# A change to a kernel

A Trainium2 kernel in raw Bass. Each change is traced through the code before it is run; then its result is given, and at the end why.

## The inputs

From the reference program:

~~~python
kernel_name = 'mk_hybrid_d1_jaxref_r8_52f1ac'
~~~

The reference program's inputs, by name, type and shape:

~~~text
L0_attn_a_x: float32 [1, 2048, 256]
L0_attn_a_Wq: float32 [256, 256]
L0_attn_a_bq: float32 [256]
L0_attn_a_Wk: float32 [64, 256]
L0_attn_a_bk: float32 [64]
L0_attn_a_Wv: float32 [64, 256]
L0_attn_a_bv: float32 [64]
L0_attn_a_Wo: float32 [256, 256]
L0_attn_a_bo: float32 [256]
L0_attn_b_Wq: float32 [256, 256]
L0_attn_b_Wk: float32 [256, 256]
L0_attn_b_Wv: float32 [256, 256]
L0_attn_b_Wo: float32 [256, 256]
L0_ffn_gate_W_packed: int32 [2048, 128]
L0_ffn_gate_scales: float32 [2048, 8]
L0_ffn_up_W_packed: int32 [2048, 128]
L0_ffn_up_scales: float32 [2048, 8]
L0_ffn_down_W_packed: int32 [256, 1024]
L0_ffn_down_scales: float32 [256, 64]
~~~

## The kernel

This version passes the check below. Parts that the changes do not touch are left out, as marked.

~~~python
from contextlib import ExitStack
import numpy as np
import concourse.bass as bass
from concourse import mybir
F32 = mybir.dt.float32
F32R = mybir.dt.float32r
I32 = mybir.dt.int32
BF16 = mybir.dt.bfloat16
ALU = mybir.AluOpType
ACT = mybir.ActivationFunctionType
AX = mybir.AxisListType
P = 128
S = 2048
D = 256
NB = S // P
KC = D // P
TW = 512
NT = S // TW
BT = TW // P
HD = 16
NHEAD = 16
GH = 4
NG = NHEAD // GH
QROWS = 3 * HD
HALF = 64
MAXROW = HALF - 1
MASKED = -1.0e30
F = 2048
# ... lines 29 to 32 left out
VC = 32
WCH = 6 * P
class Tools:
    phases = 0
    whole = None
# ... lines 38 to 40 left out
        self.at = Tools.phases
    def sb(self, name, shape, dt=F32):
        return self.ctx.enter_context(self.nc.sbuf_tensor(f"{name}_{self.at}", shape, dt))
    def ps(self, name, shape, dt=F32):
        return self.ctx.enter_context(self.nc.psum_tensor(f"{name}_{self.at}", shape, dt))
    def sem(self, name):
        return Tools.whole.enter_context(self.nc.semaphore(f"{name}_{self.at}"))
ONE = 1
def start_from_one(eng, sems):
    for sem in sems:
        eng.sem_inc(sem, ONE)
def hold(eng, per, sem, value):
    eng.wait_ge(sem, ONE + value)
# ... lines 54 to 59 left out
class Carve:
    def __init__(self, plain, rounded):
        self.regions, self.at = {False: plain, True: rounded}, {False: 0, True: 0}
    def take(self, shape, dt=F32):
        n, kind = 1, dt == F32R
        for d in shape:
            n *= d
        part = self.regions[kind][:, self.at[kind]:self.at[kind] + n]
        self.at[kind] += n
        if dt == I32:
            part = part.bitcast(dt)
        names = "abcd"[:len(shape)]
        sizes = {k: d for k, d in zip(names, shape)}
        return part if len(shape) == 1 else part.rearrange(f"p ({' '.join(names)}) -> p {' '.join(names)}", **sizes)
class Dequant:
    def __init__(self, t, carve, io, per):
        self.io, self.per = io, per
# ... lines 77 to 80 left out
        self.wv, self.wt = (carve.take((2 * NI,)) for _ in range(2))
        self.st = [carve.take((2, WCH), F32R) for _ in range(2)]
        self.s_ld = [t.sem(f"s_dq_ld{i}") for i in range(2)]
        self.s_st = [t.sem(f"s_dq_st{i}") for i in range(2)]
        self.s_x, self.s_c, self.s_wv, self.s_hl = (t.sem(n) for n in ("s_dq_x", "s_dq_c", "s_dq_wv", "s_dq_hl"))
# ... lines 86 to 102 left out
    def transpose(self, pe, j, part, out):
        pe.wait_ge(self.s_wv, j + 1)
        for c in range(3):
            at = (3 * part + c) * P
            last = pe.transpose(out[:, c * P:(c + 1) * P], self.wv[:, at:at + P], self.per["ident"][:, :])
        return last
# ... lines 109 to 111 left out
    def values(self, pool, s_f, count):
        flat = lambda x: x[:, :, :].rearrange("p n k -> p (n k)")
        r1, r2, mf, sf = self.r1[:, :], self.r2[:, :], self.mf[:, :], self.sf[:, :]
        CH = 8
        for j in range(NF):
            n, b = j, j % 2
            done = [0]
            def step(op):
                op.then_inc(self.s_c, 1)
                done[0] += 1
                pool.wait_ge(self.s_c, n * CH + done[0])
            pool.wait_ge(self.s_x, n + 1)
            if n + 2 < NF:
                self.load(pool, n + 2)
            pool.tensor_copy(mf, flat(self.mg)).then_inc(self.s_c, 1)
            done[0] += 1
            pool.tensor_scalar(r1, flat(self.mg), 4.0, -16.0, ALU.max, ALU.add).then_inc(self.s_c, 1)
            done[0] += 1
            pool.tensor_scalar(r2, flat(self.mg), 6.0, 2.0, ALU.max, ALU.mult).then_inc(self.s_c, 1)
            done[0] += 1
            step(pool.tensor_scalar(sf, flat(self.sg), -1.0, 0.5, ALU.mult, ALU.add))
            step(pool.tensor_tensor(r1, r1, r2, ALU.add))
            step(pool.tensor_tensor(mf, mf, r1, ALU.add))
            step(pool.tensor_tensor(mf, mf, sf, ALU.mult))
            sc = self.per["scales"][:, bass.ds(n, 1), :].rearrange("p o s -> p (o s)")
            pool.tensor_tensor(self.wv[:, :].rearrange("p (s n) -> p s n", n=BLK),
                               self.mf[:, :].rearrange("p (s n) -> p s n", n=BLK),
                               sc.unsqueeze(2).to_broadcast([P, 24, BLK]), ALU.mult).then_inc(self.s_wv, 1)
            pool.wait_ge(s_f, count(j))
            if j >= 2:
                pool.wait_ge(self.s_st[b], 16 * (j // 2))
            pool.tensor_copy(self.st[b][:, 0, :], self.wt[:, :]).then_inc(self.s_c, 1)
            pool.wait_ge(self.s_c, (n + 1) * CH)
            pool.tensor_tensor(self.st[b][:, 1, :], self.wt[:, :], self.st[b][:, 0, :].bitcast(F32),
                               ALU.subtract).then_inc(self.s_hl, 1)
            pool.wait_ge(self.s_hl, n + 1)
            pool.dma_start(self.per["w_scr"][bass.ds(n, 1), :, :].rearrange("o p n -> p (o n)"),
                           self.st[b][:, :, :].bitcast(F32).rearrange("p a n -> p (a n)")).then_inc(self.s_st[b], 16)
        for b in range(2):
            pool.wait_ge(self.s_st[b], 16 * NF // 2)
class NormT:
    def __init__(self, nc, t, per, slots):
        self.nc, self.per, self.slots = nc, per, slots
# ... lines 155 to 159 left out
        self.s_c, self.s_xn, self.s_t, self.s_h, self.s_l = (t.sem(n) for n in ("ln_c", "ln_xn", "ln_t", "ln_h", "ln_l"))
    def stats(self, dve, tile):
        x, st, mv = self.per["x"], self.st, self.mv
        blocks = range(tile * BT, (tile + 1) * BT)
        done = tile * 14
        def chained(op, k):
            op.then_inc(self.s_c, 1)
            dve.wait_ge(self.s_c, done + k)
# ... lines 168 to 173 left out
    def scales(self, dve, tile):
        mv, done = self.mv, tile * 14
        def chained(op, k):
            op.then_inc(self.s_c, 1)
            dve.wait_ge(self.s_c, done + k)
# ... lines 179 to 187 left out
    def norm(self, dve, tile):
        for b in range(BT):
# ... lines 190 to 192 left out
            dve.tensor_scalar(self.xn[:, b, :], self.per["x"][:, blk, :], self.mv[:, blk, 0:1],
                              self.sm[:, 1, blk:blk + 1], ALU.subtract, ALU.mult).then_inc(self.s_xn, 1)
    def turn(self, pe, blk):
# ... lines 196 to 199 left out
        for k in range(KC):
            op = pe.transpose(self.slots[blk % n][:, k, :], self.xn[:, blk % BT, k * P:(k + 1) * P], self.per["ident"][:, :])
        op.then_inc(self.s_t, 1)
    def part(self, hl, blk):
        return self.xnt[:, hl, :, blk * P:(blk + 1) * P]
    def high(self, act, blk):
        act.wait_ge(self.s_t, blk + 1)
        act.activation(self.part(0, blk), self.slots[blk % len(self.slots)][:, :, :], ACT.Copy).then_inc(self.s_h, 1)
    def low(self, dve, blk):
        dve.wait_ge(self.s_h, blk + 1)
        dve.tensor_tensor(self.part(1, blk), self.slots[blk % len(self.slots)][:, :, :], self.part(0, blk).bitcast(F32),
                          ALU.subtract).then_inc(self.s_l, 1)
    def wait_tile(self, eng, tile):
        eng.wait_ge(self.s_l, (tile + 1) * BT)
    def parts(self, k, cols):
        return self.xnt[:, 0, k, cols], self.xnt[:, 1, k, cols]
SLACK = 14
LEAD = 24
# ... lines 218 to 225 stand in the diff
    order = [(g, t) for g in range(NG) for t in (range(NT) if g % 2 == 0 else range(NT - 1, -1, -1))]
    pairs = [("M", g, t, qb, p, c) for g, t in order for qb in range(BT) for p in range(2) for c in range(t + 1)]
    first, ends, total = [], [], 0
    for g, t in order:
        first.append(total)
        total += BT * GH * (t + 1)
        ends.append(total)
    def ahead(s):
        tail = len(order) - NT
        if s < first[1]:
            return min(ends[1], LEAD + (ends[1] - LEAD) * s // (first[1] - 6))
        for k in range(1, len(order) - 1):
            if first[k] <= s < first[k + 1] and (k < NT - 1 or k >= tail):
# ... lines 239 to 241 left out
    plan, made, rows, turns = [], 0, [], []
    def after(x):
        if x[3:6] == (BT - 1, 1, x[2]):
            rows.append([("R", x[1], x[2]), 2 if x[1:3] == (0, 0) else 4])
    def pass_rows():
        for r in list(rows):
            r[1] -= 1
            if r[1] < 0:
                plan.append(r[0])
                rows.remove(r)
    def both_halves():
        x = pairs[made // 2]
        plan.extend([x + (0,), x + (1,)])
        after(x)
        pass_rows()
        return made + 2
    def pass_turns():
        for o in turns:
            o[1] -= 1
    def opening(t, counts, beside=(), after_turn=()):
        nonlocal made
        laid = relayout(t - 1, extra) if t else []
        items = projection(t, extra)
        for k, y in enumerate(items):
# ... lines 266 to 292 stand in the diff
        for kb in range(BT * (t + 1)):
            chunk, place = divmod(step - 13, 9)
            if extra and 0 <= chunk < NF and place == 0:
                plan.append(("X", chunk))
            k = step % (BT * NT * (NT + 1) // 2) - (3 if g else 8)
            if g + 1 < NG and 0 <= k < LOADS:
                plan.append(("LD", g + 1, k))
            if step in turned:
                due.append(turned[step])
            done = late.pop(0) if len(late) == LATE else None
# ... lines 303 to 310 stand in the diff
                        turns.append([("O",) + done[:2], 3])
                while rows and rows[0][0][1:] == (g, t):
                    pass_rows()
                due += later.get(s, [])
                if made % 2 == 0:
                    plan += due + [o for o, n in turns if n < 0]
                    due, turns = [], [o for o in turns if o[1] >= 0]
                plan.append(("S", g, t, kb, h))
                if made < ahead(s) or made % 2:
                    x = pairs[made // 2]
                    plan.append(x + (1 - h % 2,))
                    made += 1
                    if made % 2 == 0:
                        after(x)
                s += 1
                pass_rows()
                while made % 2 == 0 and made + 1 < ahead(s) - 1:
                    if g == 0:
                        plan.append(("FM", 2))
                    made = both_halves()
            if extra and chunk >= 0 and place == 8:
                plan.extend([("T", chunk, 0), ("T", chunk, 1)])
# ... lines 333 to 341 stand in the diff
        self.per, self.layer = per, layer
        self.shared = layer == "a"
        self.NKP = 1 if self.shared else 2
        self.VW = VC if self.shared else GH * VC
        self.qt = [c.take((2, S), F32R) for c in carves]
        self.kt = [c.take((self.NKP, S), F32R) for c in carves]
        self.vg = [c.take((NB, self.VW)) for c in carves]
        self.s_clr = t_.sem("s_clear")
        self.n_clear = 2
# ... lines 351 to 354 left out
    def load(self, sp, g, k, sem):
        u, HI, LO = g % 2, 0, 1
        if k < LOADS - 1:
            h, j, key = k // 6, k // 2 % 3, k % 2 == 1
            to = slice(HALF * h + j * HD, HALF * h + (j + 1) * HD)
            scr = self.per["k_scr" if key else "q_scr"][((HI, LO, HI) if key else (LO, HI, HI))[j], :, :]
            scr = scr.rearrange("(p e r) s -> e r p s", p=2, r=HD)
            src = scr[g, :, 0:1, :] if key and self.shared else scr[2 * g + h, :, :, :]
# ... lines 363 to 366 left out
        sp.dma_start(dst, src).then_inc(sem, 16)
class TileNorm:
    def __init__(self, t, per):
        self.per = per
# ... lines 371 to 374 left out
        self.s_c, self.s_xn, self.s_nb = t.sem("ln_c"), t.sem("ln_xn"), t.sem("ln_bias")
# ... lines 376 to 389 left out
    def scales(self, dve, tile, end):
        c = slice(tile * BT, end * BT)
        ve, y, r = (self.sm[:, k, c] for k in range(3))
        self.chained(dve, dve.tensor_scalar(ve, self.mv[:, c, 1], EPS, None, ALU.add))
        self.chained(dve, dve.tensor_scalar(r.bitcast(I32), ve.bitcast(I32), 1, None, ALU.logical_shift_right))
        self.chained(dve, dve.tensor_scalar(y.bitcast(I32), r.bitcast(I32), -1.0, float(0x5F375A00), ALU.mult, ALU.add))
        for k in range(3):
            self.chained(dve, dve.tensor_tensor(r, ve, y, ALU.mult))
            self.chained(dve, dve.scalar_tensor_tensor(out=r, in0=r, scalar=-0.5, in1=y, op0=ALU.mult, op1=ALU.mult))
            self.chained(dve, dve.scalar_tensor_tensor(out=y, in0=r, scalar=1.5, in1=y, op0=ALU.add, op1=ALU.mult))
# ... lines 400 to 402 left out
        act.activation(out, self.per["x"][:, blk, :], ACT.Identity, bias=self.nb[:, blk:blk + 1],
                       scale=self.sm[:, 1, blk:blk + 1]).then_inc(self.s_xn, 1)
def attention_block(nc, io, per, layer):
    rope = layer == "a"
    extra = rope
    with ExitStack() as ctx:
        t_ = Tools(nc, ctx)
        NPR = 4
# ... lines 411 to 417 stand in the diff
        early, late = Carve(*region), Carve(*region)
        heads = Heads(t_, [Carve(*unit), late], per, layer)
        shared, NKP = heads.shared, heads.NKP
        dq = Dequant(t_, late, io, per) if extra else None
        praw = t_.sb("probs", [P, NPR * GH * TW])
        probs = Carve(praw, None)
        pr = [probs.take((GH, TW)) for _ in range(NPR)]
        nat = Carve(praw, None).take((3, D))
        nat_late = t_.sb("nat_late", [P, 4, D]) if rope else None
        xnt = [early.take((2, KC, TW), F32R) for _ in range(2)]
        xn = early.take((BT, D))
        NST = 3 if rope else 2
        width_st = TW if rope else 2 * TW
        hi, lo = ([early.take((width_st,), F32R) for _ in range(NST)] for _ in range(2))
        sel = early.take((4, P), F32R)
        vst = [early.take((BT, NV, VC)) for _ in range(2)]
        if rope:
            cos, sin = early.take((S,)), early.take((S,))
# ... lines 436 to 441 stand in the diff
        ot = t_.sb("o_t", [P, TW])
        pad = t_.sb("key_pad", [P, 1])
        rc = [t_.sb(f"recip{i}", [P, BT * GH]) for i in range(2)]
        ln = TileNorm(t_, per)
        ring = [t_.ps(f"ring{i}", [P, 2, TW]) for i in range(2)]
        ps_s = [t_.ps(f"ps_s{i}", [P, TW]) for i in range(NSB)]
        ps_o = t_.ps("ps_o", [P, TW])
        qt, kt, vg = ([x[g % 2] for g in range(NG)] for x in (heads.qt, heads.kt, heads.vg))
        q_scr, k_scr, v_scr = per["q_scr"], per["k_scr"], per["v_scr_" + layer]
        x, wt = per["x"], per["wt_" + layer]
        s_ld = t_.sem("s_group_in")
        s_sel, s_pad = t_.sem("s_select"), t_.sem("s_key_pad")
        s_rf, s_rd, s_neg, s_s, s_e, s_pv, s_ot, s_rc = (t_.sem(n) for n in (
            "s_ring_full", "s_ring_done", "s_neg", "s_scores", "s_exp", "s_pv", "s_ot", "s_recip"))
        s_row = [t_.sem(f"s_max_row{u}") for u in range(2)]
        s_h, s_hi, s_vz, s_v0 = (t_.sem(n) for n in ("s_high", "s_part_hi", "s_v_zero", "s_v_first"))
        s_out = [t_.sem(f"s_part_out{i}") for i in range(NST)]
        s_vd = [t_.sem(f"s_v_out{i}") for i in range(2)]
        if rope:
            s_m, s_id, s_wrot, s_add, s_lo = (t_.sem(n) for n in ("s_memset", "s_ident", "s_w_rot", "s_rope_sum", "s_part_lo"))
            s_wl = [t_.sem(f"s_w_in{i}") for i in range(2)]
# ... lines 463 to 468 stand in the diff
        def places(steps):
            return {y: n for n, y in enumerate(steps)}
        def second(y):
            return y[0] == "M" and (y[:6] in seen or seen.add(y[:6]))
        scored_kinds = ("S", "R", "T", "RL")
        seen = set()
# ... lines 475 to 481 stand in the diff
        def part_no(y):
            return y[1] * NF_T + y[2]
        half = [slice(HALF * h, HALF * (h + 1)) for h in range(2)]
        plain = [slice(HALF * h, HALF * h + MAXROW) for h in range(2)]
        shifted = half
        ident, above, below = per["half_ident"], per["above"], per["below"]
        w_groups = [(0, 3, 0), (3, 2, 3), (5, 4, 0), (9, 4, 4)]
        w_landed = [16 * 4, 16 * 2, 16 * 6, 16 * 10]
        def weights(g, part):
            first, n, at = w_groups[g]
            w = per["wt_a"] if first < 5 else per["wt_b"]
            return w[:, part, :, at * P:(at + n) * P].rearrange("p k (c n) -> p c k n", c=n)
        def weights_turned(g, slot):
            n = w_groups[g][1]
            return slot[:, :, :].rearrange("p a n -> p (a n)")[:, 0:n * D].rearrange("p (c k n) -> p c k n", c=n, k=KC)
        def tile_turned(slot):
            return slot[:, :, :].rearrange("p a n -> p (a n)").rearrange("p (b k n) -> p b k n", b=BT, k=KC)
        def tile_part(t, part):
            return xnt[t % 2][:, part, :, :].rearrange("p k (b n) -> p b k n", b=BT)
        def feats(f):
            return (f * P, 64 if f == 2 else P)
        def v_block(slot, b):
            return slot[:, :, :].rearrange("p a n -> p (a n)")[:, b * VN:(b + 1) * VN]
        block = ctx.enter_context(nc.Block())
        def width(t, kb):
            return P * max(0, kb - BT * t)
# ... lines 508 to 528 left out
        def _(sp):
            if rope:
# ... lines 531 to 534 left out
                whole = pairs("a_wq") + [None] + halves("a_wo") + pairs("b_wq") + pairs("b_wk") + halves("b_wv") + halves("b_wo")
                xv = io["x"].rearrange("o (b p) d -> p (o b) d", p=P)
                for c in range(2):
                    sp.dma_start(nat[:, c, :], whole[c]).then_inc(s_wl[0], 16)
# ... lines 539 to 551 left out
            def scratch(t, f):
# ... lines 553 to 555 left out
                sp.wait_ge(s_lo if rope else s_rd, n + 1 if rope else ringed[("PJ", t, f)] + 1)
                scr = k_scr if f == NF_T - 1 else q_scr
                for a, part in enumerate((hi, lo)):
                    if rope:
                        skip, count = (HD, 64) if f == 2 else (2 * HD, P)
# ... lines 561 to 566 left out
            for y in plan:
                if y[0] == "PJ":
                    scratch(y[1], y[2])
                elif y[0] == "VJ":
                    t = y[1]
                    sp.wait_ge(s_rd, ringed[y] + 1)
                    sp.dma_start(v_scr[t * BT:(t + 1) * BT, :, heads.VW:].rearrange("b p n -> p b n"),
                                 vst[t % 2][:, :, heads.VW // VC:, :].rearrange("p b h d -> p b (h d)")).then_inc(s_vd[t % 2], 16)
                elif y[0] == "WL":
                    g = y[1]
                    if g > 1:
                        sp.wait_ge(s_rf, ringed[("W", g - 1)] + 1)
                    at, n, _ = w_groups[g]
                    for c in range(n):
                        sp.dma_start(nat_late[:, c, :], whole[at + c]).then_inc(s_wl[1], 16)
                elif y[0] == "LD":
                    _, g, k = y
                    if k == 0 and g == 1:
                        sp.wait_ge(heads.s_clr, heads.n_clear)
                        for t in range(NT):
                            written(sp, t)
                    elif k == 0:
                        gone = order[(g - 1) * NT - 1]
                        sp.wait_ge(s_pv, pvs[("PV",) + gone + (BT * (gone[1] + 1) - 1,)] + 1)
# ... lines 591 to 601 left out
        def _(pe):
            def slot(y):
                n = ringed[y[:6]]
                if n >= 2:
                    pe.wait_ge(s_rd, n - 1)
# ... lines 607 to 614 left out
            def columns(w, k, at, n):
                return w[:, 0, k, at:at + n], w[:, 1, k, at:at + n]
# ... lines 617 to 621 left out
            for y in plan:
# ... lines 623 to 626 left out
                elif y[0] == "W":
# ... lines 628 to 635 left out
                    for c in range(n):
                        for k in range(KC):
                            op = pe.transpose(dst[:, c, k, :], (nat_late if g else nat)[:, c, k * P:(k + 1) * P], per["ident"][:, :])
                    op.then_inc(s_rf, 1)
                elif y[0] == "TU":
                    t = y[1]
                    out = tile_turned(slot(y))
                    for b in range(BT):
                        pe.wait_ge(ln.s_xn, t * BT + b + 1)
                        for k in range(KC):
                            op = pe.transpose(out[:, b, k, :], xn[:, b, k * P:(k + 1) * P], per["ident"][:, :])
                    op.then_inc(s_rf, 1)
                elif y[0] == "PJ":
                    _, t, f = y
                    if f == 0:
                        pe.wait_ge(s_rd, ringed[("TU", t)] + 1)
# ... lines 652 to 657 stand in the diff
                        for k in range(KC):
                            op = split3(pe, out[0:count, a, :], columns(w, k, at, count), parts(t, k), k == 0, k == KC - 1)
# ... lines 660 to 671 stand in the diff
                    n = part_no(("PJ", t, f))
                    b = n % NST
                    if n == 0:
                        pe.wait_ge(s_sel, 5)
                    pe.wait_ge(s_lo if rope else s_rd, n + 1 if rope else ringed[("PJ", t, f)] + 1)
                    out = bank(y)
                    cols = slice(a * TW, (a + 1) * TW)
                    key = f == NF_T - 1
                    pe.matmul(out[:, :], sel[0:2 * HD, 3 if key else 0, :], lo[b][0:2 * HD, cols], start=True, stop=False)
                    pe.matmul(out[:, :], sel[0:2 * HD, 2 if key else 1, :], hi[b][0:2 * HD, cols],
                              start=False, stop=True).then_inc(s_s, 1)
                elif y[0] == "M":
                    _, g, t, qb, p, c, h = y
                    if (qb, p, c) == (0, 0, 0):
                        if g:
# ... lines 687 to 693 stand in the diff
                    w = TW if c < t else (qb + 1) * P
                    q0 = t * TW + qb * P
                    op = pe.matmul(out[:, h, 0:w], qt[g][plain[h], p, q0:q0 + P],
                                   kt[g][plain[h], p % NKP, c * TW:c * TW + w], start=True, stop=c < t)
                    if c == t:
                        for a in range(2):
                            op = pe.matmul(out[:, h, w - P:w], ident[half[h], a, :], above[half[h], a, :],
                                           start=False, stop=a == 1)
                    if y in ends:
                        op.then_inc(s_rf, 1)
                elif y[0] == "R":
# ... lines 705 to 707 left out
                    for b in range(BT):
                        last = pe.transpose(out[0:GH, b * P:(b + 1) * P], neg[rank[g, t] % 2][:, b, :], per["ident"][:, :])
                    last.then_inc(s_s, 1)
                elif y[0] == "T":
                    dq.transpose(pe, y[1], y[2], bank(y)).then_inc(s_s, 1)
                elif y[0] == "S":
                    _, g, t, kb, h = y
                    out = bank(y)
                    if kb == 0 and h == 0:
# ... lines 717 to 719 left out
                    w0 = width(t, kb)
                    diagonal = kb >= BT * t
                    op = pe.matmul(out[:, 0:TW - w0], kt[g][shifted[h % 2], (h // 2) % NKP, kb * P:(kb + 1) * P],
                                   qt[g][shifted[h % 2], h // 2, t * TW + w0:(t + 1) * TW],
                                   start=True, stop=not diagonal)
                    if diagonal:
                        for a in range(2):
                            op = pe.matmul(out[:, 0:P], ident[half[h % 2], a, :], below[half[h % 2], a, :],
                                           start=False, stop=a == 1)
                    op.then_inc(s_s, 1)
                elif y[0] == "PV":
                    _, g, t, kb, part = y
# ... lines 732 to 743 stand in the diff
                    _, g, t = y
                    pe.wait_ge(s_ot, rank[g, t] + 1)
                    out = slot(y)
                    for b in range(BT):
                        last = pe.transpose(out[:, 0, b * P:(b + 1) * P], ot[:, b * P:(b + 1) * P], per["ident"][:, :])
                    last.then_inc(s_rf, 1)
        @block.scalar
        def _(act):
            if rope:
# ... lines 753 to 755 left out
            def rotated():
                act.wait_ge(s_rd, ringed[("W", 0)] + 1)
                for hl in range(2):
                    for k in range(KC):
                        for n, src, dst in ((D, 0, 0), (64, D, D)):
                            w = wt[:, hl, k, src:src + n].bitcast(F32).rearrange("p (i j) -> p i j", j=2)
                            r = wrot[:, hl, k, dst:dst + n].rearrange("p (i j) -> p i j", j=2)
                            act.activation(r[:, :, 0], w[:, :, 1], ACT.Copy, scale=-1.0)
                            op = act.activation(r[:, :, 1], w[:, :, 0], ACT.Copy)
                op.then_inc(s_wrot, 1)
            for y in plan:
                if y[0] == "W":
                    act.wait_ge(s_rf, ringed[y] + 1)
                    act.activation(weights(y[1], 0), weights_turned(y[1], ring[ringed[y] % 2]), ACT.Copy).then_inc(s_h, 1)
                elif y[0] == "N":
                    t = y[1]
                    act.wait_ge(ln.s_nb, scaled[t])
                    if t:
                        act.wait_ge(s_rf, ringed[("TU", t - 1)] + 1)
                    for b in range(BT):
                        ln.norm(act, xn[:, b, :], t * BT + b)
                elif y[0] == "TU":
                    act.wait_ge(s_rf, ringed[y] + 1)
                    act.activation(tile_part(y[1], 0), tile_turned(ring[ringed[y] % 2]), ACT.Copy).then_inc(s_h, 1)
                    if rope and y[1] == 0:
                        rotated()
                elif y[0] == "PJ":
                    n = part_no(y)
                    b = n % NST
                    if n >= NST:
# ... lines 786 to 791 stand in the diff
                        act.wait_ge(s_rf, ringed[y] + 1)
                        act.activation(hi[b], ring[ringed[y] % 2][:, :, :].rearrange("p a n -> p (a n)"), ACT.Copy).then_inc(s_hi, 1)
                if y[0] in scored_kinds:
                    act.wait_ge(s_s, scored[y] + 1)
                    src = ps_s[scored[y] % NSB]
                if y[0] == "R":
                    k = rows[y]
                    if k >= 2:
                        act.wait_ge(s_row[k % 2], 32 * (k // 2))
                    act.activation(row[k % 2][:, :], src[0:GH, :], ACT.Copy).then_inc(s_e, 1)
                elif y[0] == "T":
                    dq.fetch(act, y[1], y[2], src).then_inc(s_e, 1)
                elif y[0] == "RL":
                    _, t, f, a = y
                    cols = slice(t * TW, (t + 1) * TW)
                    if f < NF_T - 1:
                        dst = heads.qt[0][:, f if rope else a, cols]
                        act.activation(dst, src[:, :], ACT.Copy).then_inc(s_e, 1)
                    else:
                        if (t, a) == (0, 0):
                            act.wait_ge(s_pad, 1)
                        act.activation(heads.kt[0][:, a, cols], src[:, :], ACT.Identity, bias=pad[:, 0:1]).then_inc(s_e, 1)
                elif y[0] == "S":
                    _, g, t, kb, h = y
                    n = pvs[("PV", g, t, kb)]
                    w0 = width(t, kb)
# ... lines 818 to 824 stand in the diff
                        before = ("O",) + order[k - 1]
                        act.wait_ge(s_rf, ringed[before] + 1)
                    act.activation(ot[:, :], ps_o[:, :], ACT.Copy).then_inc(s_ot, 1)
        @block.gpsimd
        def _(pool):
            def masks():
                whole = per["ident"]
                pool.memset(whole[:, :], 0.0).then_inc(s_m, 1)
                pool.wait_ge(s_m, 1)
                pool.affine_select(out=whole[:, :], in_=whole[:, :], compare_op=ALU.not_equal, fill=1.0,
# ... lines 835 to 837 left out
                pool.memset(ident[:, :, :], 0.0).then_inc(s_m, 1)
# ... lines 839 to 858 left out
            def selections():
                picks = ((0, slice(0, 1), False), (1, slice(1, 3), False), (2, slice(0, 3, 2), True), (3, slice(1, 2), True))
                pool.memset(sel[:, :, :].bitcast(F32), 0.0).then_inc(s_sel, 1)
                pool.wait_ge(s_sel, 1)
                for i, js, key in picks:
                    dst = sel[0:2 * HD, i, :].rearrange("p (h j d) -> p h j d", h=2, d=HD)[:, :, js, :]
                    n = len(range(4)[js])
                    if key and shared:
                        src = per["ident"][0:2 * HD, 0:HD].unsqueeze(1).unsqueeze(1).to_broadcast([2 * HD, 2, n, HD])
                    else:
                        src = per["ident"][0:2 * HD, 0:2 * HD].rearrange("p (h d) -> p h d", h=2).unsqueeze(2).to_broadcast([2 * HD, 2, n, HD])
                    pool.tensor_copy(dst, src).then_inc(s_sel, 1)
                pool.tensor_tensor(pad[:, :], per["ident"][:, MAXROW:MAXROW + 1], per["ident"][:, P - 1:P], ALU.add).then_inc(s_pad, 1)
            if rope:
                masks()
            selections()
            for i in range(2):
                pool.memset(vst[i][:, :, :, HD:HD + 1], 1.0).then_inc(s_vz, 1)
# ... lines 877 to 896 stand in the diff
            written(pool, NT - 1)
            pool.wait_ge(s_e, laid_out(NT - 1))
            pool.wait_ge(s_v0, NT)
            heads.clear(pool, 1)
            if extra:
                for j in range(2):
                    dq.load(pool, j)
                dq.values(pool, s_e, lambda j: scored[("T", j, 1)] + 1)
        @block.vector
        def _(dve):
            def chunk_max(y, n):
                _, g, t, qb, p, c = y
                w = TW if c < t else (qb + 1) * P
                dve.tensor_reduce(mp[rank[y[1:3]] % 2][:, qb, 2 * p:2 * p + 2, c], ring[n % 2][:, :, 0:w], AX.X, ALU.max).then_inc(s_rd, 1)
# ... lines 911 to 915 left out
            def normalize(g, t, n):
# ... lines 917 to 920 left out
                dst = per["att"][:, t * BT:(t + 1) * BT, g * GH * HD:(g + 1) * GH * HD]
                dve.tensor_tensor(dst.rearrange("p b (h d) -> p b h d", h=GH), o[:, :, :, 0:HD],
                                  rc[k % 2][:, :].rearrange("p (q h) -> p q h", q=BT).unsqueeze(3).to_broadcast([P, BT, GH, HD]),
                                  ALU.mult).then_inc(s_rd, 1)
            def signed_bias():
                dve.wait_ge(s_bias, 16 * 13)
                for r, c in ((P, slice(0, 2)), (64, slice(2, 3))):
# ... lines 928 to 930 left out
            def rope_parts(y):
                _, t, f = y
                n, count = part_no(y), feats(f)[1]
                cols = slice(t * TW, (t + 1) * TW)
                src = ring[ringed[y] % 2]
                if n == 0:
                    signed_bias()
                    dve.wait_ge(s_rope, 16 * 2)
                if n >= 2:
                    dve.wait_ge(s_lo, n - 1)
# ... lines 941 to 946 stand in the diff
                n = ringed.get(y[:6])
                if y[0] == "LS":
                    if rope:
                        dve.wait_ge(s_x[y[1]], 16)
                    ln.stats(dve, y[1])
                elif y[0] == "LC":
                    ln.scales(dve, *y[1:])
                elif y[0] == "W":
                    dve.wait_ge(s_h, turned[y] + 1)
                    dve.tensor_tensor(weights(y[1], 1), weights_turned(y[1], ring[n % 2]), weights(y[1], 0).bitcast(F32),
                                      ALU.subtract).then_inc(s_rd, 1)
                elif y[0] == "TU":
                    dve.wait_ge(s_h, turned[y] + 1)
                    dve.tensor_tensor(tile_part(y[1], 1), tile_turned(ring[n % 2]), tile_part(y[1], 0).bitcast(F32),
                                      ALU.subtract).then_inc(s_rd, 1)
                elif y[0] == "PJ" and rope:
                    rope_parts(y)
                elif y[0] == "PJ":
                    b = part_no(y) % NST
                    dve.wait_ge(s_hi, part_no(y) + 1)
                    dve.tensor_tensor(lo[b], ring[n % 2][:, :, :].rearrange("p a n -> p (a n)"), hi[b].bitcast(F32),
                                      ALU.subtract).then_inc(s_rd, 1)
                elif y[0] == "VJ":
                    t = y[1]
                    dve.wait_ge(s_rf, n + 1)
                    if t == 0:
                        dve.wait_ge(s_vz, 4)
                    if t >= 2:
                        dve.wait_ge(s_vd[t % 2], 16 * (t // 2))
                        dve.wait_ge(s_v0, t - 1)
                    src = ring[n % 2][:, :, :].rearrange("p a n -> p (a n)")[:, 0:BT * VN].rearrange("p (b h d) -> p b h d", b=BT, d=HD)
                    dst = vst[t % 2][:, :, :, 0:HD]
                    if rope:
                        dve.tensor_tensor(dst, src, bv.rearrange("p (h d) -> p h d", d=HD).unsqueeze(1).to_broadcast([P, BT, NV, HD]),
                                          ALU.add).then_inc(s_rd, 1)
                    else:
                        dve.tensor_copy(dst, src).then_inc(s_rd, 1)
                elif y[0] == "X":
                    dq.unpack(dve, y[1])
                elif y[0] == "M" and y in ends:
                    dve.wait_ge(s_rf, n + 1)
                    chunk_max(y[:6], n)
                    if y[3:6] == (BT - 1, 1, y[2]):
                        dve.wait_ge(s_rd, n + 1)
                        tile_max(y[1], y[2])
                elif y[0] == "O":
                    dve.wait_ge(s_rf, n + 1)
                    normalize(y[1], y[2], n)
def output_phase(nc, io, per, layer):
    wo = 3 * P if layer == "a" else 6 * P
    with ExitStack() as ctx:
# ... lines 998 to 1000 left out
        at = [t.sb(f"att_t{i}", [P, 2, KC, P], F32R) for i in range(2)]
        s_t, s_h, s_l, s_o, s_x, s_b = (t.sem(n) for n in ("s_t", "s_h", "s_l", "s_o", "s_x", "s_b"))
        att, x, wt = per["att"], per["x"], per["wt_" + layer]
# ... lines 1004 to 1025 left out
        def _(act):
            for b in range(NB):
# ... lines 1028 to 1030 left out
                act.activation(at[b % 2][:, 0, :, :], ps[b % 2][:, :, :], ACT.Copy).then_inc(s_h, 1)
        def add(dve, b):
# ... lines 1033 to 1035 left out
            dve.tensor_tensor(x[:, b, :], x[:, b, :], po[b % 2][:, :], ALU.add).then_inc(s_x, 1)
        @block.vector
        def _(dve):
            for b in range(NB):
                dve.wait_ge(s_h, b + 1)
                dve.tensor_tensor(at[b % 2][:, 1, :, :], ps[b % 2][:, :, :], at[b % 2][:, 0, :, :].bitcast(F32),
                                  ALU.subtract).then_inc(s_l, 1)
# ... lines 1043 to 1046 left out
        def _(pool):
            for b in range(NB if layer == "a" else 0):
                pool.tensor_tensor(x[:, b, :], x[:, b, :], per["bo"][:, :], ALU.add).then_inc(s_b, 1)
def mlp_phase(nc, io, per, store):
    LAG = 2
    with ExitStack() as ctx:
# ... lines 1053 to 1065 left out
        s_gu, s_sq, s_arg, s_th, s_gl, s_i, s_ih, s_il, s_d, s_dx, s_out = (t.sem(n) for n in (
# ... lines 1067 to 1071 left out
        def _(sp):
            for n in range(NF):
                sp.dma_start(w[:, n, :, :].bitcast(F32).rearrange("p a n -> p (a n)"), per["w_scr"][n, :, :]).then_inc(s_w[n], 16)
            if store:
# ... lines 1076 to 1079 left out
                sp.wait_ge(s_out, 16 * NT)
        @block.tensor
        def _(pe):
# ... lines 1083 to 1117 left out
            ln.wait_tile(pe, NT - 1)
# ... lines 1119 to 1123 left out
        def _(act):
# ... lines 1125 to 1127 left out
            def tile(i):
# ... lines 1129 to 1134 left out
                def third(i, n):
# ... lines 1136 to 1138 left out
                    act.activation(ih[n % NI][:, :], ti[n % 2][:, :], ACT.Copy).then_inc(s_ih, 1)
# ... lines 1140 to 1154 left out
        def _(dve):
# ... lines 1156 to 1161 left out
            def add(i):
                dve.wait_ge(s_d, ONE + i * NF + NF)
                x = per["x"][:, bass.ds(i * BT, BT), :]
                dve.tensor_tensor(x, x, ps_d[:, :, :], ALU.add).then_inc(s_dx, 1)
            def tile(i):
                beside = isinstance(i, int)
                for n in range(NF):
# ... lines 1169 to 1172 left out
                    dve.scalar_tensor_tensor(out=ta[b][:, :], in0=ta[b][:, :], scalar=1.0, in1=ps_g[b][:, :],
                                             op0=ALU.add, op1=ALU.mult).then_inc(s_arg, 1)
# ... lines 1175 to 1177 left out
                    dve.scalar_tensor_tensor(out=tb[b][:, :], in0=tb[b][:, :], scalar=1.0, in1=ps_g[b][:, :],
                                             op0=ALU.add, op1=ALU.mult).then_inc(s_gl, 1)
# ... lines 1180 to 1191 left out
        def _(pool):
            start_from_one(pool, [s_il])
            with pool.Fori(0, NT) as i:
                for n in range(NF):
                    pool.wait_ge(s_ih, ONE + i * NF + (n + 1))
                    pool.tensor_tensor(il[n % NI][:, :], ti[n % 2][:, :], ih[n % NI][:, :].bitcast(F32),
                                       ALU.subtract).then_inc(s_il, 1)
# ... lines 1199 to 1203 left out
def build(nc, io):
    Tools.phases = 0
    with ExitStack() as ctx:
        Tools.whole = ctx
        t = Tools(nc, ctx)
        per = {
            "x": t.sb("x", [P, NB, D]),
            "wt_b": t.sb("w_t_b", [P, 2, KC, 8 * P], F32R),
            "ident": t.sb("ident", [P, P]),
# ... lines 1213 to 1220 left out
            "held": t.sem("s_held"), "s_w": [t.sem(f"s_w{n}") for n in range(NF)],
# ... lines 1222 to 1255 left out
~~~

## The check

Each version is built for the chip and then run in the instruction-level simulator with its race detector on. The run must end, and the outputs must be finite and agree with the reference within bounds. A version can fail by a data race, a semaphore race, a deadlock, NaN or inf, wrong values, a read of memory that it has not written, or a refusal by the build. The simulator fills memory that was never written with NaN and refuses most reads of bytes that still belong to an earlier tile. The race detector takes semaphore waits and drains, with what follows from them, as order. Queue order serves between TensorE's matmuls and transposes, except in the row-tile case below; on another engine it does not order a compute instruction's write after an earlier compute instruction's read, whatever the distance. It also counts as data races, when nothing orders them, two engines on one PSUM bank and 32-partition quadrant, reads included; two matmuls from different row tiles of one tiling mode into one bank and quadrant; and two Pool instructions in which different Q7 cores both read or both write the same 16 partitions, the cores being counted from each operand's start partition. A wait on an engine's compute instruction covers its earlier compute instructions. Most reads of SBUF or PSUM bytes last written under another tensor's name are refused, padding included.

## Change 1, to the kernel above

~~~diff
--- before.py
+++ after.py
@@ -218,8 +218,11 @@
 LOADS = 13
 WARM = {(0, 0): 8, (0, 1): 24}
 LATE = 2
+WHOLE = 2
 def projection(t, shared):
-    return [("PJ", t, f) for f in range(3 if shared else 2)] + [("VJ", t)]
+    return [("PJ", t, f) for f in range(3)] if shared else [("PJ", t, 0), ("PJ", t, 1), ("VJ", t)]
+def values(t, shared):
+    return [("VJ", t)] if shared else []
 def relayout(t, shared):
     return [[("RL", t, f, 0)] for f in range(3)] if shared else [[("RL", t, f, a) for a in range(2)] for f in range(2)]
 def attention_plan(extra):
@@ -266,27 +269,24 @@
             plan.extend(laid[k] if k < len(laid) else [])
             plan.append(y)
             if k == 0:
+                plan.extend(values(t - 1, extra) if t else [])
                 plan.extend(beside)
-            if k == len(items) - 3:
+            if k == (1 if extra else 0):
                 plan.extend([("TU", t + 1), ("F", 6), *after_turn])
             for _ in range(counts[k - len(items)] if counts else 0):
                 made = both_halves()
                 plan.append(("F", 4))
-    plan += [("LS", 0), ("LC", 0, 1), ("N", 0), ("LS", 1)]
-    if extra:
-        plan += [("LS", 2), ("W", 0), ("LS", 3), ("TU", 0), ("F", 12), ("LC", 1, 4), ("N", 1)]
-        opening(0, [], [], [("N", 2)])
-    else:
-        plan += [("F", 40), ("TU", 0), ("F", 12), ("LC", 1, 2), ("N", 1)]
-        opening(0, [], [("LS", 2)], [("LS", 3), ("LC", 2, 4), ("N", 2)])
-    opening(1, [0, 0, 2, 2], [], [("N", 3)])
-    opening(2, [2, 2, 2, 2] if extra else [2, 3, 3])
+    plan += [("LS", 0), ("LC", 0, 1), ("N", 0), ("LS", 1)] + ([("W", 0)] if extra else [("F", 40)])
+    plan += [("TU", 0), ("F", 12), ("LC", 1, 2), ("N", 1)]
+    opening(0, [], [("LS", 2)], [("LS", 3), ("LC", 2, 4), ("N", 2)])
+    opening(1, [0, 0, 4] if extra else [0, 2, 2], [], [("N", 3)])
+    opening(2, [2, 2, 4] if extra else [2, 3, 3])
     later = {}
     laid, items = relayout(NT - 2, extra), projection(NT - 1, extra)
     for k, y in enumerate(items):
-        later[k * BT * GH // len(items)] = (laid[k] if k < len(laid) else []) + [y]
+        later[k * BT * GH // len(items)] = (laid[k] if k < len(laid) else []) + [y] + (values(NT - 2, extra) if k == 0 else [])
     for k, x in enumerate(relayout(NT - 1, extra)):
-        later[BT * GH + 2 + 4 * k] = x
+        later[BT * GH + 2 + 4 * k] = x + (values(NT - 1, extra) if k == 0 else [])
     turned = {30: ("WL", 1), 36: ("W", 1), 42: ("WL", 2), 50: ("W", 2), 56: ("WL", 3), 64: ("W", 3)} if extra else {}
     late, due, s, step = [], [], 0, 0
     for g, t in order:
@@ -303,8 +303,9 @@
             for h in range(GH):
                 if done and h % 2 == 0:
                     at = done[2] - BT * done[1]
-                    if at < 2 or h == (0 if at == BT - 1 else 2):
-                        plan.append(("PV",) + done + (1 if at >= 2 else h // 2,))
+                    whole = at >= 2 or done[0] == 0 and done[1] < NT - 1
+                    if not whole or h == (0 if at == BT - 1 else 2):
+                        plan.append(("PV",) + done + (WHOLE if whole else h // 2,))
                     if h:
                         pass_turns()
                     if h == 0 and at == BT - 1:
@@ -333,9 +334,7 @@
             late.append((g, t, kb))
             step += 1
     for done in late:
-        for half in range(2):
-            if half or done[2] - BT * done[1] < 2:
-                plan.append(("PV",) + done + (half,))
+        plan.append(("PV",) + done + (WHOLE,))
     return order, plan + [o for o, _ in turns] + [("O",) + order[-1]]
 class Heads:
     def __init__(self, t_, carves, per, layer):
@@ -411,7 +410,7 @@
         NSB = 3
         NV = NG if rope else NHEAD
         VN = NV * HD
-        u_plain, r_plain = NB * (VC if rope else GH * VC), 8272 if rope else 5120
+        u_plain, r_plain = NB * (VC if rope else GH * VC), 8784 if rope else 5120
         u_round, r_round = 2 * S + (S if rope else 2 * S), 9216 if rope else 8704
         unit = [t_.sb("unit_plain", [P, u_plain]), t_.sb("unit_rounded", [P, u_round], F32R)]
         region = [t_.sb("region_plain", [P, r_plain]), t_.sb("region_rounded", [P, r_round], F32R)]
@@ -436,6 +435,7 @@
             bias, sign, bv = early.take((3, 2)), early.take((1,)), early.take((64,))
             wrot = early.take((2, KC, D + 64), F32R)
             ra, rb = ([early.take((TW,)) for _ in range(2)] for _ in range(2))
+            vt = early.take((TW,))
         mp = [t_.sb(f"chunk_max{i}", [P, BT, GH, NT]) for i in range(2)]
         neg = [t_.sb(f"neg_max{i}", [P, BT, GH]) for i in range(2)]
         row = [t_.sb(f"max_row{i}", [GH, TW], F32R) for i in range(2)]
@@ -463,6 +463,7 @@
             s_x = [t_.sem(f"s_x_in{i}") for i in range(NT)]
             s_bias, s_rope, s_later = t_.sem("s_bias_in"), t_.sem("s_rope_in"), t_.sem("s_scales_in")
             s_bs, s_ra = t_.sem("s_bias_sign"), t_.sem("s_rope_a")
+            s_vt = t_.sem("s_v_turned")
         NF_T, N_OUT = 3 if rope else 2, 16 * 2
         order, plan = attention_plan(extra)
         rank = {x: k for k, x in enumerate(order)}
@@ -475,7 +476,7 @@
         ends = places([y for y in plan if second(y)])
         ringed = places(list(dict.fromkeys(y[:6] for y in plan if y[0] in ("M", "O", "W", "TU", "PJ", "VJ"))))
         scored, rows = places([y for y in plan if y[0] in scored_kinds]), places([y for y in plan if y[0] == "R"])
-        pvs = places([y[:4] for y in plan if y[0] == "PV" and y[4] == 1])
+        pvs = places([y[:4] for y in plan if y[0] == "PV" and y[4]])
         scaled = {t: n for n, y in enumerate([y for y in plan if y[0] == "LC"], 1) for t in range(y[1], y[2])}
         turned = places([y for y in plan if y[0] in ("W", "TU")])
         last_v = ringed[("VJ", NT - 1)] + 1
@@ -652,6 +653,8 @@
                     out = slot(y)
                     for a in range(2):
                         at, count = feats(f) if rope else ((2 * f + a) * P, P)
+                        if rope and a == 0:
+                            count = P
                         if rope and (t, f, a) == (0, 0, 1):
                             pe.wait_ge(s_wrot, 1)
                         w = wrot if rope and a else wt
@@ -660,12 +663,15 @@
                     op.then_inc(s_rf, 1)
                 elif y[0] == "VJ":
                     t = y[1]
+                    if rope:
+                        pe.wait_ge(s_vt, t + 1)
                     out = slot(y)
-                    at = 2 * P + 64 if rope else 4 * P
                     for b in range(BT):
-                        for k in range(KC):
+                        if rope:
+                            op = pe.transpose(v_block(out, b), vt[64:P, b * P:(b + 1) * P], per["ident"][64:P, 64:P])
+                        for k in range(0 if rope else KC):
                             op = split3(pe, v_block(out, b), parts(t, k, slice(b * P, (b + 1) * P)),
-                                        columns(wt, k, at, VN), k == 0, k == KC - 1)
+                                        columns(wt, k, 4 * P, VN), k == 0, k == KC - 1)
                     op.then_inc(s_rf, 1)
                 elif y[0] == "RL":
                     _, t, f, a = y
@@ -687,7 +693,6 @@
                             pe.wait_ge(s_ld, heads.n_load * g)
                         else:
                             pe.wait_ge(s_e, laid_out(t))
-                            pe.wait_ge(s_v0, t + 1)
                     out = ring[ringed[y[:6]] % 2] if y in ends else slot(y)
                     warm(beside, out[:, 0, :])
                     beside = 0
@@ -732,12 +737,14 @@
                     pe.wait_ge(s_e, scored[("S", g, t, kb, GH - 1)] + 1)
                     if kb == 0:
                         pe.wait_ge(s_ot, rank[g, t])
-                    c = slice(max(width(t, kb), TW // 2 * part), TW // 2 * (part + 1))
+                        if g == 0:
+                            pe.wait_ge(s_v0, t + 1)
+                    c = slice(max(width(t, kb), TW // 2 if part == 1 else 0), TW if part else TW // 2)
                     n = pvs[y[:4]]
                     for h in range(GH):
                         v = vg[g][:, kb, 0:VC] if shared else vg[g][:, kb, h * VC:(h + 1) * VC]
                         last = pe.matmul(ps_o[32 * h:32 * h + VC, c], v, pr[n % NPR][:, h, c],
-                                         start=kb == 0 and part == 0, stop=kb == BT * (t + 1) - 1)
+                                         start=kb == 0 and part != 1, stop=kb == BT * (t + 1) - 1)
                     if part:
                         last.then_inc(s_pv, 1)
                 elif y[0] == "O":
@@ -786,6 +793,11 @@
                         act.wait_ge(s_out[b], N_OUT * (n // NST))
                     if rope:
                         count = feats(y[2])[1]
+                        if y[2] == 2:
+                            act.wait_ge(s_rf, ringed[y] + 1)
+                            if y[1]:
+                                act.wait_ge(s_rf, ringed[("VJ", y[1] - 1)] + 1)
+                            act.activation(vt[64:P, :], ring[ringed[y] % 2][64:P, 0, :], ACT.Copy).then_inc(s_vt, 1)
                         act.wait_ge(s_add, n + 1)
                         act.activation(hi[b][0:count, :], ra[n % 2][0:count, :], ACT.Copy).then_inc(s_hi, 1)
                     else:
@@ -818,7 +830,7 @@
                     if h == 0 and n >= NPR:
                         act.wait_ge(s_pv, n - NPR + 1)
                     act.activation(pr[n % NPR][:, h, w0:TW], src[:, 0:TW - w0], ACT.Exp, scale=SCALE).then_inc(s_e, 1)
-                elif y[0] == "PV" and y[4] == 1 and y[3] == BT * (y[2] + 1) - 1:
+                elif y[0] == "PV" and y[4] and y[3] == BT * (y[2] + 1) - 1:
                     act.wait_ge(s_pv, pvs[y[:4]] + 1)
                     k = rank[y[1:3]]
                     if k:
@@ -877,20 +889,21 @@
                 pool.memset(vst[i][:, :, :, HD + 1:VC], 0.0).then_inc(s_vz, 1)
             if rope:
                 biases(pool)
-            for t in range(NT):
-                if rope:
-                    for f in range(NF_T):
-                        n = part_no(("PJ", t, f))
-                        count = feats(f)[1]
-                        a, b = ra[n % 2][0:count, :], rb[n % 2][0:count, :]
-                        pool.wait_ge(s_rd, ringed[("PJ", t, f)] + 1)
-                        pool.tensor_tensor(a, a, b, ALU.add).then_inc(s_add, 1)
-                        pool.wait_ge(s_hi, n + 1)
-                        pool.tensor_tensor(lo[n % NST][0:count, :], a, hi[n % NST][0:count, :].bitcast(F32),
-                                           ALU.subtract).then_inc(s_lo, 1)
-                pool.wait_ge(s_rd, ringed[("VJ", t)] + 1)
-                pool.tensor_copy(heads.vg[0][:, t * BT:(t + 1) * BT, :].rearrange("p b (h d) -> p b h d", d=VC),
-                                 vst[t % 2][:, :, 0:heads.VW // VC, :]).then_inc(s_v0, 1)
+            for y in plan:
+                if y[0] == "PJ" and rope:
+                    n = part_no(y)
+                    count = feats(y[2])[1]
+                    a, b = ra[n % 2][0:count, :], rb[n % 2][0:count, :]
+                    pool.wait_ge(s_rd, ringed[y] + 1)
+                    pool.tensor_tensor(a, a, b, ALU.add).then_inc(s_add, 1)
+                    pool.wait_ge(s_hi, n + 1)
+                    pool.tensor_tensor(lo[n % NST][0:count, :], a, hi[n % NST][0:count, :].bitcast(F32),
+                                       ALU.subtract).then_inc(s_lo, 1)
+                elif y[0] == "VJ":
+                    t = y[1]
+                    pool.wait_ge(s_rd, ringed[y] + 1)
+                    pool.tensor_copy(heads.vg[0][:, t * BT:(t + 1) * BT, :].rearrange("p b (h d) -> p b h d", d=VC),
+                                     vst[t % 2][:, :, 0:heads.VW // VC, :]).then_inc(s_v0, 1)
             pool.wait_ge(s_rf, last_v)
             pool.wait_ge(s_rd, last_v)
             written(pool, NT - 2)
@@ -941,6 +954,8 @@
                 dve.wait_ge(s_rf, ringed[y] + 1)
                 dve.scalar_tensor_tensor(out=ra[n % 2][0:count, :], in0=src[0:count, 0, :], scalar=bias[0:count, f, 0:1],
                                          in1=cos[0:count, cols], op0=ALU.add, op1=ALU.mult).then_inc(s_ra, 1)
+                if f == 2:
+                    dve.wait_ge(s_vt, t + 1)
                 dve.scalar_tensor_tensor(out=rb[n % 2][0:count, :], in0=src[0:count, 1, :], scalar=bias[0:count, f, 1:2],
                                          in1=sin[0:count, cols], op0=ALU.add, op1=ALU.mult).then_inc(s_rd, 1)
             for y in plan:
~~~

### Trace

1. Hunks in order.
 - `projection` and `values`: for `extra`, `VJ` leaves the item list.
 - `opening`: `values(t - 1)` after the first PJ; `TU` trigger at k 1 or 0; LS/LC/N order; counts; `later`.
 - PV emission: a part `WHOLE` = 2.
 - `r_plain` 8272 to 8784; new `vt` and `s_vt`; `pvs` filter.
 - PE: PJ takes 128 rows for a == 0; VJ becomes transposes of `vt`; `s_v0` wait moves from M to PV; PV columns and start flag.
 - ACT: writes `vt`; PV test.
 - Pool: loop over `plan`.
 - DVE: wait on `s_vt` before the releasing instruction.

2. Plan items, extra. `len(items)` is 3. The old trigger `len(items) - 3` gave k = 1 with four items, and 0 with three; the new constants give the same. Counts `[0, 0, 4]` and `[2, 2, 4]` are indexed -3, -2, -1. opening(1) lays RL(0,0..2) before its items, so the four pairs of tile 0 at k = 2 follow RL(0,2). opening(2) makes pairs 4 to 7 at k = 0 and 1, then four pairs of tile 1 at k = 2, after RL(1,2). The total is 12 pairs, 24 halves, which equals `LEAD`. Layer b keeps its lists.

3. `later`: PJ(3,f) at s = 0, 5, 10, with RL(2,f) ahead of each, and VJ(2) at 0. RL(3,f) at 18, 22, 26, with VJ(3) at 18. Can an M of tile 2 be planned before RL(2,2)? `ahead` for s < 16 is capped at `ends[1]` = 48 halves, which is the end of tile 1, so tile 2 starts at 16 or later. RL(2,2) is due at 10 and goes out at the next even `made`. It precedes.

4. Norm order. LC(0,1), LC(1,2), LC(2,4) give `scaled` = 1, 2, 3, 3. N(0), N(1), N(2), N(3) each follow their LC. LS 2 sits in opening(0) after PJ(0,0), LS 3 and LC(2,4) after TU(1), N(2) after these. DVE waits `s_x[y[1]]` in LS. The omitted stats lines cannot be read, but layer b already ran this order.

5. PJ with count 128, f = 2: columns 256 to 383 of `wt_a`. `w_groups[0]` = (0, 3, 0) fills 384 columns, and the old VJ used 2 * P + 64 = 320, so rows 64 to 127 of the product are V transposed. The rotated half stays at 64 rows, within `wrot`'s D + 64. Output is one bank of 512 fp32.

6. `vt`: ACT waits `s_rf` for PJ(t,2), then copies ring rows 64:128 of bank a = 0. DVE may read rows 0:64 of that bank at the same time. Is it a bank conflict? The Trainium skill's PSUM page puts collisions per bank and 32-partition quadrant; quadrants 2, 3 against 0, 1 are disjoint. DVE's second instruction uses bank a = 1.

7. Can PE overwrite the ring while ACT still reads? The release `s_rd` is on DVE's second instruction, which comes after `wait_ge(s_vt, t + 1)`. So `slot` for ring n + 2 implies ACT has read. Closed.

8. Reuse of `vt`. ACT at t = 1, 2, 3 waits `s_rf` for VJ(t-1), whose last transpose carries the increment. VJ(t-1) follows PJ(t,0) in the plan, before PJ(t,2), for t = 3 also (s = 0 against 10). PE reads after `s_vt` ≥ t + 1, and VJ(t) follows PJ(t,2), including VJ(3) at 18.

9. Cycle test for PJ(1,2): DVE waits `s_vt` 2; ACT needs `s_rf` of VJ(0); PE needs `s_vt` 1 and a ring slot freed by an earlier DVE item. ACT's `s_add` wait comes after its `vt` copy, and Pool's add needs the DVE release, which needs only `vt`. No circle.

10. The transposes: input `vt[64:P, 128 columns]`, identity `ident[64:P, 64:P]`, both starting at partition 64, K = 64, output [128, 64]. VN = 4 * 16 = 64, so four blocks occupy 256 columns of one bank. Everything is F32, and the diagonal block is an identity. Nothing accumulates, so cleared bits do no harm. Row tile 64 against an M write from row tile 0 in that bank: `slot` waits `s_rd` of the earlier occupant, whose DVE read followed its matmuls, so they are ordered.

11. Pool in plan order: VJ(0) comes between PJ(1,0) and PJ(1,1). DVE's wait `s_lo` ≥ n - 1 concerns earlier PJ items. DVE at VJ(2) waits `s_v0` ≥ 1 and `s_vd[0]` ≥ 16, both from VJ(0). SP also walks the plan. Every wait points backward. `s_lo` and `s_v0` totals are unchanged.

12. The removed M wait on `s_v0`: it also ordered Pool's `masks()` before the use of `ident`, `above`. Is that lost? M still waits `s_e` ≥ `laid_out(t)`; the RL behind it on PE waited `s_sel` ≥ 5 and, in rope, `s_lo`, Pool increments issued after `masks()`. A wait covers the earlier Pool instructions. The value copy itself is read only by PV, which waits `s_v0` ≥ t + 1 at kb == 0.
 In layer b VJ(0) is inside opening(0); in layer a VJ(3) is at 18, while PV(0,3,0) comes after s = 96.

13. PV columns. Part 2, kb in a full block: 0:512, start at kb 0 over the bank. kb with at = 1: 128:512. at = 3: 384:512. Tile (0,3) uses parts 0 and 1 for at < 2: 0:256 with start, then 256:512 without start onto cleared bits, as before; its at = 2, 3 give 256:512 and 384:512. Each kb has exactly one item with `y[4]` nonzero, so `pvs` and `s_pv` agree. ACT's final test takes part 2. The late tail is (3,0) kb 2 and 3, the same ranges as before.

14. Probability slots: NPR = 4; ACT at S n waits PV n - 4, emitted at step n - 2. PE waits `s_e` for head 3 of that kb before reading four heads. Closed.

15. Region carving, plain, in elements: xn 1024, vst 1024, cos and sin 4096, bias, sign and bv 71, ra and rb 2048: 8263. With 512 it is 8775, under 8784. SBUF grows 2 KiB per partition; the total depends on left-out allocations and cannot be formed.

16. `late` is carved from the same regions as `vt` and aliases other early buffers. Pool waits `s_rf` and `s_rd` ≥ `last_v` before clearing and dequant loads; that covers VJ(3), the last reader, and every earlier ring item. RL(3) readers of hi/lo are covered by `laid_out(NT - 1)`, stores by `written`.

17. No fault was found. The riskiest new access is ACT's read of ring rows 64:128 beside DVE and its later overwrite; `dve.wait_ge(s_vt, t + 1)` before the release closes it. What remains is the unseen SBUF total. The forecast is a pass.

Verdict before the run: it passes the check (chance of passing: 81 in 100).

### Result

The version passed the check. It also gave the right result on a Trainium2 chip.

## Why change 1 passed

A near version deadlocked:

~~~text
DeadlockException: Deadlock detected!
simulate(): machine quiescent with 19 timeline(s) still parked — deadlock:
  core 0 I-423: parked on SemWait { wait: SyncWait { sync_type: semaphore, id: 136, ant_name: Some("s_exp_4"), wait_mode: sem_ge_imm, wait_value: Some(3), wait_reg: None }, receive_overhead_ns: 12 }
  core 0 I-5874: parked on SemWait { wait: SyncWait { sync_type: semaphore, id: 135, ant_name: Some("s_scores_4"), wait_mode: sem_ge_imm, wait_value: Some(3), wait_reg: None }, receive_overhead_ns: 4 }
[cut]
~~~

From that version to this one:

~~~diff
--- before.py
+++ after.py
@@ -280,6 +280,6 @@
     plan += [("TU", 0), ("F", 12), ("LC", 1, 2), ("N", 1)]
     opening(0, [], [("LS", 2)], [("LS", 3), ("LC", 2, 4), ("N", 2)])
-    opening(1, [0, 2, 2] if extra else [0, 2, 2], [], [("N", 3)])
-    opening(2, [2, 3, 3])
+    opening(1, [0, 0, 4] if extra else [0, 2, 2], [], [("N", 3)])
+    opening(2, [2, 2, 4] if extra else [2, 3, 3])
     later = {}
     laid, items = relayout(NT - 2, extra), projection(NT - 1, extra)
~~~

The tightest place is where score pairs enter the plan. `projection` now gives three items for `extra`; `opening` lays `RL(t-1, k)` before item k, and the key part, f = 2, arrives only at k = 2. An `M` of a tile waits `pe.wait_ge(s_e, laid_out(t))` on the same PE queue that must issue those `RL` matmuls.

`[0, 0, 4]` creates its four pairs at k = 2, after `RL(0,2)`. `[2, 2, 4]` adds pairs 4 to 7, the rest of tile 0's eight, at k = 0 and 1. Tile 1's first pair, number 8, comes at k = 2, after `RL(1,2)`.

The near version's `[0, 2, 2]` puts tile 0 pairs at k = 1. I-423 waits for `s_exp_4` ≥ 3, likely that `M`; I-5874 waits for `s_scores_4` ≥ 3, likely ACT on `RL(0,2)`, since `scored[y] + 1` is 3 there. That matmul stands behind the `M`. Its `[2, 3, 3]` would also reach pair 8 at k = 1, before `RL(1,2)`.

Layer b keeps both lists because its two `RL` lists are laid by k = 1. The deciding rule comes from the code: an `M` must follow its tile's last `RL` in the plan. The message confirms the stall.

The trace in hindsight. Step 2 decided it: it placed tile 0's four pairs after `RL(0,2)` and tile 1's first four after `RL(1,2)`, and its 12 pairs, 24 halves, recount correctly. Step 3 settles the same question for tile 2.

One phrase of step 2 is false: "lays RL(0,0..2) before its items". Each `RL(0,k)` is laid just before `PJ(1,k)`, so `PJ(1,0)` and `PJ(1,1)` precede `RL(0,2)`; this interleaving is why the counts matter.

Steps 4 and 12 lean on left-out lines (`stats`, `laid_out`), and steps 15 and 17 leave the SBUF total open. The pass settles that the build accepts the space, and the chip run gave the right result.

To carry over. When a plan's item list is shortened and its counts are indexed by item, check for each tile that every relayout it waits on is placed before its first score matmul on the same PE queue.
